# A change to a kernel

A Trainium2 kernel in raw Bass. Each change is traced through the code before it is run; then its result is given, and at the end why.

## The inputs

From the reference program:

~~~python
kernel_name = 'mk_cond_resid_d2_seqx_r2_fb6e60'
~~~

The reference program's inputs, by name, type and shape:

~~~text
x: float32 [8, 512, 512]
cond_1024: float32 [8, 512]
L0_cond_Wx: float32 [512, 2048]
L0_cond_Wh: float32 [512, 2048]
L0_cond_b: float32 [2048]
L1_cond_conv_b: float32 [512]
L1_cond_Wp: float32 [512, 128]
L1_cond_bp: float32 [128]
L1_cond_Ws: float32 [512, 64]
L1_cond_bs: float32 [64]
L1_cond_A_log: float32 [64]
L1_cond_dt_log: float32 [64]
L1_cond_Wo: float32 [64, 512]
L1_cond_bo: float32 [512]
~~~

## The kernel

This version passes the check below. Parts that the changes do not touch are left out, as marked.

~~~python
import concourse.bass as bass
from concourse import mybir
from contextlib import ExitStack
def lstm_ssm_kernel(nc: bass.Bass, x, cond, Wx, Wh, b, conv_b, Wp, bp, Ws, bs, A_log, dt_log, Wo, bo, out):
    f32 = mybir.dt.float32
    f32r = mybir.dt.float32r
    f16 = mybir.dt.float16
    bf16 = mybir.dt.bfloat16
    i32 = mybir.dt.int32
    ALU = mybir.AluOpType
    ACT = mybir.ActivationFunctionType
    NB, T, D, H, G, N = 8, 512, 512, 512, 4, 64
    KC = D // 128
    TB = 32
    NBLK = T // TB
    COLS = NB * TB
    TAPS = 8
    HALO = (TAPS - 1) * NB
    ROW = HALO + COLS
    TT = TB // 2
    NG = T // TT
    TS = 8
    SC = 4096.0
    XR = 4
    HS = 4
    SERIES = 7
    ctx = ExitStack()
    with ctx:
        def sb(name, shape, dt=f32):
            return ctx.enter_context(nc.sbuf_tensor(name, shape, dt))
        def bank(name):
            return ctx.enter_context(nc.psum_tensor(name, [128, 512], f32))
        def sem(name):
            return ctx.enter_context(nc.semaphore(name))
# ... lines 35 to 44 left out
        yt = sb("yt", [128, XR, KC, ROW])
        h32 = sb("h32", [128, KC, HS, NB])
# ... lines 47 to 49 left out
        ot = sb("ot", [128, 2, D])
# ... lines 51 to 54 left out
        woa = sb("woa", [N + 1, D])
# ... lines 56 to 60 left out
        ident = sb("ident", [128, 128])
        diag = sb("diag", [128, 128])
        ones = sb("ones", [128, 128], f32r)
        top = sb("top", [128, 8])
# ... lines 65 to 76 left out
        w2 = sb("w2", [N, COLS])
# ... lines 78 to 80 left out
        ys = sb("ys", [N + 1, 2, COLS])
# ... lines 82 to 84 left out
        scratch = nc.dram_tensor("xw_rows", [2, KC, 128, 512], f32, kind="Internal").ap()
        rec = [bank("recA"), bank("recB")]
        pw = [bank("pw0"), bank("pw1")]
# ... lines 88 to 90 left out
        po = bank("po")
# ... lines 92 to 99 left out
        s_out = [sem(f"s_out{i}") for i in range(2)]
        s_zero, s_ident = sem("s_zero"), sem("s_ident")
        s_os = [sem(f"s_os{q}") for q in range(2)]
        s_h32 = [sem(f"s_h32{q}") for q in range(2)]
        s_rec = [sem(f"s_rec{q}") for q in range(2)]
        s_xtr, s_xmm = sem("s_xtr"), sem("s_xmm")
        s_umm, s_bcmm, s_omm, s_cbmm = sem("s_umm"), sem("s_bcmm"), sem("s_omm"), sem("s_cbmm")
        s_vt, s_st, s_bits, s_top, s_raw = (sem(n) for n in ("s_vt", "s_st", "s_bits", "s_top", "s_raw"))
        s_tr = [sem(f"s_tr{q}") for q in range(2)]
        s_add = [sem(f"s_add{q}") for q in range(2)]
# ... lines 110 to 115 left out
        s_yadd, s_halo, s_wpk, s_cb = sem("s_yadd"), sem("s_halo"), sem("s_wpk"), sem("s_cb")
# ... lines 117 to 120 left out
        s_dtv, s_drive, s_scan, s_ys = sem("s_dtv"), sem("s_drive"), sem("s_scan"), sem("s_ys")
        s_tg = [sem(f"s_tg{q}") for q in range(2)]
        s_tc = [sem(f"s_tc{q}") for q in range(2)]
        s_seed = [sem(f"s_seed{q}") for q in range(2)]
        s_whi, s_whi_d = sem("s_whi"), sem("s_whi_d")
        s_xev, s_wev, s_oev = sem("s_xev"), sem("s_wev"), sem("s_oev")
        s_abs, s_pos, s_ssig, s_ct, s_usb = (sem(n) for n in ("s_abs", "s_pos", "s_ssig", "s_ct", "s_usb"))
        convb_col = lambda c: vecT[:, 16 + c:17 + c]
        cond_col = lambda k, c: vecT[:, 20 + 4 * k + c:21 + 4 * k + c]
# ... lines 130 to 135 left out
        def steps_of(a, m, i):
            return a[:, TB * m + TT * i:TB * m + TT * i + TT, :]
        brow = [xs[z:z + 1, :, :].rearrange("p c n -> p (c n)") for z in (0, 32)]
        def tile_bank(g, c):
            return (pw[0], pw[1], pu, po)[c] if g == 0 else pw[c % 2]
        rawx = [xs[:, :, :].rearrange("p c n -> p (c n)"),
                yt[:, 2:4, :, :].rearrange("p m k r -> p (m k r)")[:, 0:G * H],
                wlo[:, 0:2, :, :].rearrange("p k c f -> p (k c f)").bitcast(f32),
                wlo[:, 2:4, :, :].rearrange("p k c f -> p (k c f)").bitcast(f32)]
        rawm = [r.rearrange("p (g c j u) -> p c j g u", g=G, c=KC, j=4) for r in rawx]
        WX = (2, 0, 3, 1)
        def due(t, first, rate, count):
            return range(max(0, (t - first) * rate), min(count, (t - first + 1) * rate))
        LAST = NBLK - 2
        pieces = [(n, 0, TB) for n in range(NBLK - 1)] + [(NBLK - 1, a, e) for a, e in ((0, 16), (16, 32))]
        NP = len(pieces)
        pieces_of = {n: [i for i, p in enumerate(pieces) if p[0] == n] for n in range(NBLK)}
        MANY = (4, 6, 12)
        EARLY = 8
        def span(i):
            n, a, e = pieces[i]
            return n, a, e, NB * (e - a)
        def conv_order(i):
            n, a, e, cols = span(i)
            if i < NP - 1:
                return [(c, k, a, e) for k in range(TAPS) for c in range(KC)]
            reach = [min(e, e - HS + TAPS - 1 - k) for k in range(TAPS)]
            return ([(c, k, a, reach[k]) for k in range(TAPS) for c in range(KC)] +
                    [(c, k, reach[k], e) for k in range(TAPS) for c in range(KC) if reach[k] < e])
        def rcp_parts(key):
            return 1 if key < 2 or span(key - 2)[3] <= COLS // 2 else 4
        rcp_count = [sum(rcp_parts(f) for f in range(key + 1)) for key in range(NP + 2)]
        def soft_order(key):
            return ["abs", "pos", "sig"], ["den"] + ["rcp"] * rcp_parts(key) + ["w", "w2", "top"] + ["term"] * SERIES + ["sum"]
        def post_order(i):
            on_act, on_dve = soft_order(i + 2)
            return ["u"] + on_act + ["c"] + on_dve + ["drive"] + ["scan"] * NB + ["ys"]
        par_order = sum(soft_order(0), []) + ["dtv"] + sum(soft_order(1), []) + ["dtv", "decay"]
        PAR = (6, 3)
        WPK = (14, 2)
        CB = 24
        def x_base(g):
            return TT * (g - 2) + 1
        def ev_when(g):
            return x_base(g) + KC - 1
        dve_load = [0.0] * (2 * T)
        for t in range(HS - 1, T, HS):
            dve_load[t] += 0.2
        for g in range(2, NG):
            for part in range(2):
                dve_load[ev_when(g) + 2 + part] += 0.34
        DVE_COST = {"den": 0.33, "rcp": 0.46, "w": 0.34, "w2": 0.34, "top": 0.34, "term": 0.44, "sum": 0.44,
                    "drive": 0.44, "scan": 0.2, "ys": 0.35}
        conv_when, post_at, u_when, out_when = {}, {}, {}, {}
        begin = T - TB + 1
        for i, (n, a, e) in enumerate(pieces):
            jobs = len(conv_order(i))
            if i < LAST:
                base = TB * n + TB
                slow = i < LAST - 2
                conv_when[i] = [(0, 6, base + 5, 2), (6, jobs, base + 8, 1)] if slow else [(0, jobs, base + 5, 2)]
                u_when[i] = [base + z for z in ((31, 32, 33, 34) if slow else (19, 20, 21, 22))]
                slot = max(conv_when[i][-1][2] + (jobs - conv_when[i][-1][0] - 1) // conv_when[i][-1][3], u_when[i][-1]) + 1
                room = 0.65 if n < NBLK - 5 else 0.9
                post_at[i] = []
                for name in post_order(i):
                    if name == "den":
                        slot += 1
                    while name in DVE_COST and dve_load[slot] + DVE_COST[name] > room:
                        slot += 1
                    dve_load[slot] += DVE_COST.get(name, 0.0)
                    post_at[i].append(slot)
                out_when[n, 0] = (slot + 1, slot + 2, slot + 3)
                out_when[n, 1] = (slot + 4, slot + 5, slot + 6)
                continue
            many = MANY[i - LAST]
            slot = max(begin + 1, TB * n + e)
            if i == NP - 1:
                conv_when[i] = [(0, KC * TAPS, T - HS, EARLY), (KC * TAPS, jobs, T, jobs)]
                u_when[i] = [T] * KC
                slot = T + 1
            else:
                rate = (3, 5)[i - LAST]
                conv_when[i] = [(0, jobs, slot, rate)]
                u_when[i] = [slot + 1] * KC
                slot += (jobs - 1) // rate + 1
            begin = slot
            post_at[i] = [begin + j // many for j in range(len(post_order(i)))]
            slot = begin + (len(post_order(i)) - 1) // many + 2
            if i == LAST:
                out_when[n, 0] = (slot, slot + 1, slot + 2)
                out_when[n, 1] = (slot + 3, slot + 4, slot + 5)
            elif a < TT <= e:
                out_when[n, 0] = (slot, slot + 1, slot + 1)
        out_when[NBLK - 1, 1] = (T + 1, slot, slot)
        END = slot + 1
        pe_load = [0.0] * (END + 1)
# ... lines 233 to 238 left out
        for when in out_when.values():
# ... lines 240 to 259 left out
        def tiles_done(t):
            return [(g, c) for g, c, k, part in project_at[t] if (k, part) == (KC - 1, 3)]
        block = ctx.enter_context(nc.Block())
        @block.sync
        def _(sync):
            def load_x(g):
                sync.wait_ge(s_xtr, g - 1)
                if g == 2:
                    sync.wait_ge(s_bits, 2)
                sync.dma_start(xn[:, g % 2, :], steps_of(x, g // 2, g % 2)).then_inc(s_xn[g % 2], 16)
            def rows_out(g, c):
                sync.wait_ge(s_wev, KC * g + c + 1)
                if c == 0 and g >= 2:
                    for z in range(2):
                        sync.wait_ge(s_seedin[z], 256 * (g - 1))
                sync.dma_start(scratch[g % 2, c, :, :], xs[:, c, :]).then_inc(s_rows[c], 16)
            def rows_back(g, c, z):
                if c == 0:
                    if 2 * g + z >= 2:
                        sync.wait_ge(s_seed[1], TS * (2 * g + z - 1))
                    else:
                        sync.wait_ge(s_whi, z + 1)
                        sync.wait_ge(s_wlo, z + 1)
                sync.wait_ge(s_rows[c], 16 * (g + 1))
                back = scratch[g % 2, c, :, :].rearrange("(t q) (j f) -> j q t f", q=2 * NB, j=4)
                for j in range(4):
                    sync.dma_start(seed[32 * j:32 * j + 2 * NB, z, :, c // 2, 128 * (c % 2):128 * (c % 2) + 128],
                                   back[j, :, TS // 2 * z:TS // 2 * z + TS // 2, :]).then_inc(s_seedin[z], 16)
# ... lines 288 to 319 left out
            for t in range(END):
# ... lines 321 to 330 left out
                for n in range(NBLK):
                    for i in range(2):
                        if out_when[n, i][2] == t:
                            sync.wait_ge(s_oev, 2 * n + i + 1)
                            sync.dma_start(steps_of(out, n, i).rearrange("b t d -> t b d"),
                                           ot[:, i, :]).then_inc(s_out[i], 16)
            for i in range(2):
                sync.wait_ge(s_out[i], 16 * NBLK)
        @block.gpsimd
        def _(pool):
            pool.memset(ident[:, :], 0.0).then_inc(s_zero, 1)
            pool.wait_ge(s_zero, 1)
            pool.affine_select(out=ident[:, :], in_=ident[:, :], compare_op=ALU.not_equal, fill=1.0, base=0,
# ... lines 344 to 350 left out
            for t in range(T):
                pool.wait_ge(s_tg[0], t + 1)
                pool.tensor_scalar(osc[0][:, :], act[0][:, 2, :], 1.0, SC, ALU.add, ALU.mult).then_inc(s_os[0], 1)
                for q in range(2):
                    pool.wait_ge(s_tc[q], t + 1)
# ... lines 356 to 362 left out
        def _(pe):
            def x_transpose(g, k):
                if k == 0:
                    pe.wait_ge(s_xn[g % 2], 16 * (g // 2 + 1))
                    if g:
                        pe.wait_ge(s_xev, g)
                ins = pe.transpose(px[:, 128 * k:128 * k + 128], xn[:, g % 2, 128 * k:128 * k + 128], ident[:, :])
                if k == KC - 1:
                    ins.then_inc(s_xtr, 1)
# ... lines 372 to 387 left out
            def first_project():
                pe.wait_ge(s_smT, 1)
                pe.wait_ge(s_xev, 1)
                for at, k in enumerate(WX):
# ... lines 392 to 394 left out
                    for c in range(KC):
                        ins = pe.matmul(tile_bank(0, c)[:, :], yt[:, 0, k, HALO:HALO + 128], rawm[k][:, c, :, :, :],
                                        start=(at == 0), stop=False)
                        if c == KC - 1:
                            ins.then_inc(s_raw, 1)
                        if at == KC - 1:
                            x_project(0, c, k, 3)
            def recur(t, half, k):
                if half == 0 and k % 2 == 0:
                    pe.wait_ge(s_h[k // 2], t + 1)
                if k == 0:
                    pe.wait_ge(s_seed[half], t + 1)
                for h in (h0b if t == 0 else [hb[(t - 1) % 2]]):
                    for w in (whi, wlo):
# ... lines 409 to 413 left out
                if k == KC - 1:
                    ins.then_inc(s_rec[half], 1)
            def y_u(i, k):
                n, a, e, cols = span(i)
                if k == 0:
                    pe.wait_ge(s_yadd, (TB * n + e - 1) // HS + 1)
                    if i:
                        pe.wait_ge(s_usb, i)
                    else:
                        pe.wait_ge(s_wev, KC)
                for z in range(2):
                    some = slice(z * cols // 2, z * cols // 2 + cols // 2)
                    src = yt[:, n % XR, k, HALO + NB * a:HALO + NB * e]
                    ins = pe.matmul(pu[N * z:N * z + N, some], ws[:, k, :], src[:, some],
                                    start=(k == 0), stop=(k == KC - 1))
                if k == KC - 1:
                    ins.then_inc(s_umm, 1)
            def conv_bias():
                pe.wait_ge(s_late, 16 * 6)
                pe.wait_ge(s_vecT, 1)
                for c in range(KC):
                    ins = pe.matmul(pbc[:, 0:1], wp[:, c, :], convb_col(c), start=(c == 0), stop=(c == KC - 1))
                ins.then_inc(s_cbmm, 1)
            def conv(i, j):
                n, a, e, cols = span(i)
                order = conv_order(i)
                c, k, lo, hi = order[j]
                if j == 0:
                    if i == 0:
                        pe.wait_ge(s_cb, 2)
                        pe.wait_ge(s_wpk, TAPS * KC)
                    else:
                        pe.wait_ge(s_ct, i)
                    pe.wait_ge(s_halo, n + 1)
                last = hi - 1 + k - (TAPS - 1)
                if last >= 0:
                    pe.wait_ge(s_yadd, (TB * n + last) // HS + 1)
                ins = pe.matmul(pbc[:, NB * (lo - a):NB * (hi - a)], wpk[:, k, c, :],
                                yt[:, n % XR, c, NB * (lo + k):NB * (hi + k)],
                                start=(j == 0), stop=(j == len(order) - 1), skip_group_check=True)
                if j == len(order) - 1:
                    ins.then_inc(s_bcmm, 1)
            def o_residual(n, i, c):
                if c == 0:
                    pe.wait_ge(s_yadd, (TB * n + TT * i + TT - 1) // HS + 1)
                    if (n, i) != (0, 0):
                        pe.wait_ge(s_oev, 2 * n + i)
                    else:
                        pe.wait_ge(s_wev, KC)
                pe.matmul(po[:, 128 * c:128 * c + 128], yt[:, n % XR, c, HALO + 128 * i:HALO + 128 * i + 128],
                          ident[:, :], start=(c == 0), stop=False, is_transpose=True)
            def o_matmul(n, i, z):
                if z == 0:
                    pe.wait_ge(s_ys, 1 + max(p for p in pieces_of[n] if pieces[p][1] < TT * i + TT))
                half = slice(D // 2 * z, D // 2 * z + D // 2)
                ins = pe.matmul(po[:, half], ys[:, n % 2, 128 * i:128 * i + 128], woa[:, half],
                                start=False, stop=(z == 1))
                if z == 1:
                    ins.then_inc(s_omm, 1)
            def beside(t):
                for i in range(NP):
                    for k in range(KC):
                        if u_when[i][k] == t:
                            y_u(i, k)
                    for lo, hi, first, rate in conv_when[i]:
                        for j in due(t, first, rate, hi - lo):
                            conv(i, lo + j)
                for n in range(NBLK):
                    for i in range(2):
                        if out_when[n, i][0] == t:
                            for c in range(KC):
                                o_residual(n, i, c)
                        for z in range(2):
                            if out_when[n, i][1 + z] == t:
                                o_matmul(n, i, z)
                for g in range(2, NG):
                    for k in range(KC):
                        if x_base(g) + k == t:
                            x_transpose(g, k)
                for g, c, k, part in project_at[t]:
                    x_project(g, c, k, part)
# ... lines 495 to 525 left out
        def _(act_eng):
# ... lines 527 to 545 left out
            def x_rows(g, c):
                act_eng.wait_ge(s_xmm, KC * g + c + 1)
                if g == 0 and c == 0:
                    act_eng.wait_ge(s_wxl, 2)
                if g:
                    act_eng.wait_ge(s_rows[c], 16 * g)
                dst = xs[:, c, :].rearrange("p (j g u) -> p j g u", j=4, g=G)
                src = tile_bank(g, c)[:, :].rearrange("p (j g u) -> p j g u", j=4, g=G)
                act_eng.activation(dst[:, :, 0:3, :], src[:, :, 0:3, :], ACT.Copy)
                act_eng.activation(dst[:, :, 3, :], src[:, :, 3, :], ACT.Copy, scale=2.0).then_inc(s_wev, 1)
            def seeds(t, q):
                if t % TS == 0 and q == 0:
                    act_eng.wait_ge(s_seedin[t // TS % 2], 256 * (t // TT + 1))
                act_eng.activation(rec[q][:, 0:256], seed[:, t // TS % 2, t % TS // 2, q, :],
                                   ACT.Copy, scale=mask[:, t % 2:t % 2 + 1]).then_inc(s_seed[q], 1)
            def soft(key, name, src, bias, cols):
                if name == "abs":
                    act_eng.activation(av[:, 0:cols], src, ACT.Abs, bias=bias).then_inc(s_abs, 1)
                elif name == "pos":
                    act_eng.activation(sp[:, 0:cols], src, ACT.Relu, bias=bias).then_inc(s_pos, 1)
                elif name == "sig":
                    act_eng.wait_ge(s_abs, key + 1)
                    act_eng.activation(sg[:, 0:cols], av[:, 0:cols], ACT.Sigmoid, scale=-1.0).then_inc(s_ssig, 1)
            def post(i, name):
                n, a, e, cols = span(i)
                half = cols // 2
                if name == "u":
                    act_eng.wait_ge(s_umm, i + 1)
                    if i:
                        act_eng.wait_ge(s_scan, i)
                    else:
                        act_eng.wait_ge(s_dtv, 2)
                        act_eng.wait_ge(s_late, 16 * 6)
                    act_eng.activation(us[:, 0:half], pu[0:N, 0:half], ACT.Identity, bias=smT[:, 2:3])
                    act_eng.activation(us[:, half:cols], pu[N:2 * N, half:cols], ACT.Identity,
                                       bias=smC[N:2 * N, 1:2]).then_inc(s_usb, 1)
                elif name == "c":
                    if i:
                        act_eng.wait_ge(s_ys, i)
                    act_eng.activation(ct[:, 0:cols], pbc[N:2 * N, 0:cols], ACT.Tanh,
                                       bias=smC[N:2 * N, 0:1]).then_inc(s_ct, 1)
                else:
                    if name == "abs":
                        act_eng.wait_ge(s_bcmm, i + 1)
                    soft(i + 2, name, pbc[0:N, 0:cols], smT[:, 0:1], cols)
            def param(j):
                key = 0 if j < par_order.index("dtv") else 1
                col = (4, 3)[key]
                if par_order[j] == "abs":
                    if key:
                        act_eng.wait_ge(s_dtv, 1)
                    else:
                        act_eng.wait_ge(s_smT, 1)
                soft(key, par_order[j], smT[:, col:col + 1], 0.0, 1)
            def o_store(n, i):
                act_eng.wait_ge(s_omm, 2 * n + i + 1)
                if n:
                    act_eng.wait_ge(s_out[i], 16 * n)
                act_eng.activation(ot[:, i, :], po[:, :], ACT.Copy).then_inc(s_oev, 1)
            def beside(t):
                for i in range(NP):
                    order = post_order(i)
                    for j in range(len(order)):
                        if post_at[i][j] == t:
                            post(i, order[j])
                for j in due(t, *PAR, len(par_order)):
                    param(j)
                for n in range(NBLK):
                    for i in range(2):
                        if out_when[n, i][2] == t:
                            o_store(n, i)
                for g in range(2, NG):
                    for part in range(2):
                        if ev_when(g) + part == t:
                            x_evacuate(g, part)
                for g, c in tiles_done(t):
                    x_rows(g, c)
            def gates(t, q):
                act_eng.wait_ge(s_add[q], t + 1)
                act_eng.activation(act[q][:, 0:G, :].rearrange("p g n -> p (g n)"),
                                   pre[q][:, :, :, :].rearrange("p g c b -> p (g c b)"), ACT.Tanh, scale=gain).then_inc(s_tg[q], 1)
            def opened(t):
                act_eng.wait_ge(s_tg[1], t + 1)
                act_eng.activation(osc[1][:, :], act[1][:, 2, :], ACT.Copy, bias=SC, scale=SC).then_inc(s_os[1], 1)
            def tanh_c(t, q):
                act_eng.wait_ge(s_c[q], t + 2)
                act_eng.activation(tc[q][:, :], act[q][:, 4, :], ACT.Tanh, scale=0.5).then_inc(s_tc[q], 1)
            def wx_high(k):
                act_eng.wait_ge(s_wx[k], 16)
                act_eng.activation(wxh[:, k, :], rawx[k], ACT.Copy).then_inc(s_wxh, 1)
            def wh_high(k):
                dst = whi[:, k, :, :].rearrange("p c (g u) -> p g c u", g=G)
                src = wst[k].rearrange("p (g c u) -> p g c u", g=G, u=32)
                act_eng.activation(dst[:, 0:3, :, :], src[:, 0:3, :, :], ACT.Copy, scale=scale[:, 0:1])
                act_eng.activation(dst[:, 3, :, :], src[:, 3, :, :], ACT.Copy, scale=top[:, 7:8]).then_inc(s_whi, 1)
# ... lines 641 to 677 left out
        def _(dve):
            def x_low(g, part):
                m, i = g // 2, g % 2
                if part == 0:
                    dve.wait_ge(s_xev, g + 1)
                    if g >= 2:
                        dve.wait_ge(s_xmm, KC * (g - 1))
                ks = slice(2 * part, 2 * part + 2)
                ins = dve.tensor_tensor(xl[:, g % 2, ks, :], yt[:, m % XR, ks, HALO + 128 * i:HALO + 128 * i + 128],
                                        xh[:, g % 2, ks, :].bitcast(f32), ALU.subtract)
                if part:
                    ins.then_inc(s_xlow, 1)
            def wx_low(k):
                dve.wait_ge(s_wxh, WX.index(k) + 1)
                dve.tensor_tensor(wxl[:, k, :], rawx[k], wxh[:, k, :].bitcast(f32), ALU.subtract).then_inc(s_wxl, 1)
            SCALES = ((slice(0, 3), scale[:, 0:1]), (slice(3, 4), top[:, 7:8]))
            def wh_high(k):
                for some, by in SCALES:
                    ins = dve.tensor_scalar(whi[:, k, :, :].rearrange("p c (g u) -> p g c u", g=G)[:, some, :, :],
                                            wst[k].rearrange("p (g c u) -> p g c u", g=G, u=32)[:, some, :, :],
                                            by, None, ALU.mult)
                ins.then_inc(s_whi_d, 1)
# ... lines 700 to 717 left out
            def open_(t, q):
                dve.wait_ge(s_rec[q], t + 1)
                dve.transpose(tr[q][:, :, :, :, :].rearrange("p c g z b -> p (c g z b)"),
                              rec[q][:, 0:256]).then_inc(s_tr[q], 1)
            def add(t, q):
                dve.wait_ge(s_tr[q], t + 1)
                dve.tensor_tensor(pre[q][:, :, :, :].rearrange("p g c b -> p c g b"), tr[q][:, :, :, 0, :],
                                  tr[q][:, :, :, 1, :], ALU.add).then_inc(s_add[q], 1)
            def product(t, q):
                dve.wait_ge(s_tg[q], t + 1)
                dve.scalar_tensor_tensor(prod[q][:, :, :], act[q][:, 0:2, :], 1.0, act[q][:, 3:5, :],
                                         ALU.add, ALU.mult).then_inc(s_prod[q], 1)
            def cell(t, q):
                dve.wait_ge(s_prod[q], t + 1)
                dve.scalar_tensor_tensor(act[q][:, 4, :], prod[q][:, 1, :], 0.5, prod[q][:, 0, :],
                                         ALU.mult, ALU.add).then_inc(s_c[q], 1)
            def high(t, q):
                dve.wait_ge(s_tc[q], t + 1)
                dve.wait_ge(s_os[q], t + 1)
                dve.tensor_tensor(hb[t % 2][:, 2 * q:2 * q + 2, 0:NB], osc[q][:, :].rearrange("p (c b) -> p c b", c=2),
                                  tc[q][:, :].rearrange("p (c b) -> p c b", c=2), ALU.mult).then_inc(s_hh[q], 1)
            def low(t, q):
                dve.wait_ge(s_h32[q], t + 1)
                dve.wait_ge(s_hh[q], t + 1)
                dve.tensor_tensor(hb[t % 2][:, 2 * q:2 * q + 2, NB:2 * NB], h32[:, 2 * q:2 * q + 2, t % HS, :],
                                  hb[t % 2][:, 2 * q:2 * q + 2, 0:NB], ALU.subtract).then_inc(s_h[q], 1)
            def output(t):
                n = t // TB
                if t == HS - 1:
                    dve.wait_ge(s_raw, KC)
                if t % TB == HS - 1:
                    dve.wait_ge(s_xlow, 2 * n + 1)
                at = HALO + NB * (t % TB - HS + 1)
                y = yt[:, n % XR, :, at:at + HS * NB]
                dve.scalar_tensor_tensor(y, h32[:, :, :, :].rearrange("p k s b -> p k (s b)"), 0.5 / SC, y,
                                         ALU.mult, ALU.add).then_inc(s_yadd, 1)
            def y_halo(n):
                if n == 0:
                    dve.memset(yt[:, 0, :, 0:HALO], 0.0).then_inc(s_halo, 1)
                    return
                dve.wait_ge(s_yadd, TB * n // HS)
                dve.tensor_copy(yt[:, n % XR, :, 0:HALO], yt[:, (n - 1) % XR, :, COLS:ROW]).then_inc(s_halo, 1)
            def scaled(j):
                k, c = j // KC, j % KC
                if j == 0:
                    dve.wait_ge(s_late, 16 * 6)
                dve.tensor_scalar(wpk[:, k, c, :], wp[:, c, :], cond_col(k, c), None, ALU.mult).then_inc(s_wpk, 1)
            def bias_sum():
                dve.wait_ge(s_cbmm, 1)
                dve.tensor_tensor(smT[:, 0:1], smT[:, 0:1], pbc[0:N, 0:1], ALU.add).then_inc(s_cb, 1)
                dve.tensor_tensor(smC[N:2 * N, 0:1], smC[N:2 * N, 0:1], pbc[N:2 * N, 0:1], ALU.add).then_inc(s_cb, 1)
            def soft(key, name, z, cols):
                S = lambda a: a[:, 0:cols]
                if name == "den":
                    dve.wait_ge(s_ssig, key + 1)
                    dve.tensor_scalar(S(av), S(sg), -1.0, 2.0, ALU.mult, ALU.add).then_inc(s_den, 1)
                elif name == "rcp":
                    some = slice(z * cols // rcp_parts(key), (z + 1) * cols // rcp_parts(key))
                    dve.wait_ge(s_den, key + 1)
                    dve.reciprocal(acc[:, some], av[:, some]).then_inc(s_rcp, 1)
                elif name == "w":
                    dve.wait_ge(s_rcp, rcp_count[key])
                    dve.tensor_tensor(S(sg), S(sg), S(acc), ALU.mult).then_inc(s_w, 1)
                elif name == "w2":
                    dve.wait_ge(s_w, key + 1)
                    dve.tensor_tensor(S(w2), S(sg), S(sg), ALU.mult).then_inc(s_w2, 1)
                elif name == "top":
                    dve.wait_ge(s_w2, key + 1)
                    dve.tensor_scalar(S(acc), S(w2), 1.0 / (2 * SERIES + 1), None, ALU.mult).then_inc(s_ser, 1)
                elif name == "term":
                    i = SERIES - 1 - z
                    dve.wait_ge(s_ser, (SERIES + 1) * key + 1 + z)
                    dve.scalar_tensor_tensor(S(acc), S(acc), 1.0 / (2 * i + 1), S(w2) if i else S(sg),
                                             ALU.add, ALU.mult).then_inc(s_ser, 1)
                elif name == "sum":
                    dve.wait_ge(s_ser, (SERIES + 1) * (key + 1))
                    dve.wait_ge(s_pos, key + 1)
                    dve.scalar_tensor_tensor(S(sp), S(acc), 2.0, S(sp), ALU.mult, ALU.add).then_inc(s_sp, 1)
            def post(i, name, z):
                n, a, e, cols = span(i)
                if name == "drive":
                    dve.wait_ge(s_sp, i + 3)
                    dve.wait_ge(s_usb, i + 1)
                    dve.scalar_tensor_tensor(sp[:, 0:cols], sp[:, 0:cols], dtv[:, 0:1], us[:, 0:cols],
                                             ALU.mult, ALU.mult).then_inc(s_drive, 1)
                elif name == "scan":
                    if z == 0:
                        dve.wait_ge(s_drive, i + 1)
                    init = 0.0
                    if i:
                        before = pieces[i - 1][2] - pieces[i - 1][1]
                        init = st[:, (i - 1) % 2, before - 1, z:z + 1]
                    ins = dve.tensor_tensor_scan(st[:, i % 2, 0:e - a, z], dec[:, 0:e - a], sp[:, z:cols:NB], init,
                                                 ALU.mult, ALU.add)
                    if z == NB - 1:
                        ins.then_inc(s_scan, 1)
                elif name == "ys":
                    dve.wait_ge(s_scan, i + 1)
                    dve.wait_ge(s_ct, i + 1)
                    if n >= 2:
                        dve.wait_ge(s_omm, 2 * (n - 2) + 2)
                    dve.tensor_tensor(ys[0:N, n % 2, NB * a:NB * e], ct[:, 0:cols],
                                      st[:, i % 2, 0:e - a, :].rearrange("p t b -> p (t b)"),
                                      ALU.mult).then_inc(s_ys, 1)
                else:
                    soft(i + 2, name, z, cols)
            def param(j):
                key = 0 if j <= par_order.index("dtv") else 1
                name = par_order[j]
                if name == "dtv":
                    dve.wait_ge(s_sp, key + 1)
                    dve.tensor_copy(dtv[:, key:key + 1], sp[:, 0:1]).then_inc(s_dtv, 1)
                elif name == "decay":
                    dve.wait_ge(s_dtv, 2)
                    dve.tensor_tensor(decay[:, :], dtv[:, 0:1], dtv[:, 1:2], ALU.mult).then_inc(s_dec, 1)
                    dve.wait_ge(s_dec, 2)
                    dve.tensor_scalar(decay[:, :], decay[:, :], -1.0, 1.0, ALU.mult, ALU.add).then_inc(s_dec, 1)
                    dve.wait_ge(s_dec, 3)
                    dve.tensor_scalar(dec[:, :], dec[:, :], decay[:, 0:1], None, ALU.mult).then_inc(s_dec, 1)
                else:
                    z = par_order[:j].count(name) - key * (SERIES if name == "term" else 1)
                    soft(key, name, z, 1)
            def beside(t):
                if (t + 1) % TB == 0 and t + 1 < T:
                    y_halo((t + 1) // TB)
                for i in range(NP):
                    order = post_order(i)
                    for j in range(len(order)):
                        if post_at[i][j] == t:
                            post(i, order[j], order[:j].count(order[j]))
                for g in range(2, NG):
                    for part in range(2):
                        if ev_when(g) + 2 + part == t:
                            x_low(g, part)
                for j in due(t, *PAR, len(par_order)):
                    param(j)
                for j in due(t, *WPK, TAPS * KC):
                    scaled(j)
                if t == CB + 1:
                    bias_sum()
            dve.memset(ys[N:N + 1, :, :], 1.0).then_inc(s_ones, 1)
            dve.memset(dec[:, :], 1.0).then_inc(s_dec, 1)
            for q in range(2):
                dve.memset(act[q][:, 4, :], 0.0).then_inc(s_c[q], 1)
# ... lines 862 to 865 left out
            dve.tensor_reduce(diag[:, 0:16], ident[:, :].rearrange("p (q b) -> p q b", b=NB),
                              mybir.AxisListType.X, ALU.max).then_inc(s_mask, 1)
            dve.wait_ge(s_mask, 1)
            for z in range(2):
                dve.tensor_reduce(mask[:, z:z + 1], diag[:, z:16:4], mybir.AxisListType.X, ALU.max).then_inc(s_mask, 1)
            def largest(k):
                dve.wait_ge(s_wh[k], 16)
                dve.tensor_reduce(top[:, k:k + 1], wst[k], mybir.AxisListType.X, ALU.max,
                                  apply_absolute_value=True).then_inc(s_max, 1)
            largest(0)
            largest(1)
# ... lines 877 to 931 left out
            for t in range(END):
                if t < T:
# ... lines 934 to 940 left out
                    high(t, 0)
                    cell(t, 1)
                    low(t, 0)
                    high(t, 1)
                    low(t, 1)
                    if (t + 1) % HS == 0:
                        output(t)
                beside(t)
_INS = ['x', 'cond_1024', 'L0_cond_Wx', 'L0_cond_Wh', 'L0_cond_b', 'L1_cond_conv_b', 'L1_cond_Wp', 'L1_cond_bp',
        'L1_cond_Ws', 'L1_cond_bs', 'L1_cond_A_log', 'L1_cond_dt_log', 'L1_cond_Wo', 'L1_cond_bo']
_OUTS = [((8, 512, 512), 'float32')]
def kernel(**inputs):
# ... lines 953 to 958 left out
    for name in _INS:
        a = _np.ascontiguousarray(inputs[name])
        arrays[f"in_{name}_dram"] = a
        args.append(nc.dram_tensor(f"in_{name}_dram", a.shape, _mybir.dt.from_np(a.dtype), kind="ExternalInput").ap())
    for i, (shape, dtype) in enumerate(_OUTS):
        dt = _mybir.dt.from_np(_np.dtype(dtype))
        args.append(nc.dram_tensor(f"out_{i}_dram", shape, dt, kind="ExternalOutput").ap())
# ... lines 966 to 970 left out
~~~

## The check

Each version is built for the chip and then run in the instruction-level simulator with its race detector on. The run must end, and the outputs must be finite and agree with the reference within bounds. A version can fail by a data race, a semaphore race, a deadlock, NaN or inf, wrong values, a read of memory that it has not written, or a refusal by the build. The simulator fills memory that was never written with NaN and refuses most reads of bytes that still belong to an earlier tile.

## Change 1, to the kernel above

~~~diff
--- before.py
+++ after.py
@@ -1,3 +1,4 @@
+import math
 import concourse.bass as bass
 from concourse import mybir
 from contextlib import ExitStack
@@ -103,7 +104,7 @@
         s_h32 = [sem(f"s_h32{q}") for q in range(2)]
         s_rec = [sem(f"s_rec{q}") for q in range(2)]
         s_xtr, s_xmm = sem("s_xtr"), sem("s_xmm")
-        s_umm, s_bcmm, s_omm, s_cbmm = sem("s_umm"), sem("s_bcmm"), sem("s_omm"), sem("s_cbmm")
+        s_umm, s_bcmm, s_omm, s_omm0, s_cbmm = (sem(n) for n in ("s_umm", "s_bcmm", "s_omm", "s_omm0", "s_cbmm"))
         s_vt, s_st, s_bits, s_top, s_raw = (sem(n) for n in ("s_vt", "s_st", "s_bits", "s_top", "s_raw"))
         s_tr = [sem(f"s_tr{q}") for q in range(2)]
         s_add = [sem(f"s_add{q}") for q in range(2)]
@@ -123,7 +124,7 @@
         s_tc = [sem(f"s_tc{q}") for q in range(2)]
         s_seed = [sem(f"s_seed{q}") for q in range(2)]
         s_whi, s_whi_d = sem("s_whi"), sem("s_whi_d")
-        s_xev, s_wev, s_oev = sem("s_xev"), sem("s_wev"), sem("s_oev")
+        s_xev, s_wev, s_oev, s_oev_d = sem("s_xev"), sem("s_wev"), sem("s_oev"), sem("s_oev_d")
         s_abs, s_pos, s_ssig, s_ct, s_usb = (sem(n) for n in ("s_abs", "s_pos", "s_ssig", "s_ct", "s_usb"))
         convb_col = lambda c: vecT[:, 16 + c:17 + c]
         cond_col = lambda k, c: vecT[:, 20 + 4 * k + c:21 + 4 * k + c]
@@ -138,6 +139,10 @@
         brow = [xs[z:z + 1, :, :].rearrange("p c n -> p (c n)") for z in (0, 32)]
         def tile_bank(g, c):
             return (pw[0], pw[1], pu, po)[c] if g == 0 else pw[c % 2]
+        def out_cols(n, i, z):
+            if (n, i) == (NBLK - 1, 1):
+                return (po, pw[0])[z][:, 0:D // 2]
+            return po[:, D // 2 * z:D // 2 * z + D // 2]
         rawx = [xs[:, :, :].rearrange("p c n -> p (c n)"),
                 yt[:, 2:4, :, :].rearrange("p m k r -> p (m k r)")[:, 0:G * H],
                 wlo[:, 0:2, :, :].rearrange("p k c f -> p (k c f)").bitcast(f32),
@@ -150,8 +155,9 @@
         pieces = [(n, 0, TB) for n in range(NBLK - 1)] + [(NBLK - 1, a, e) for a, e in ((0, 16), (16, 32))]
         NP = len(pieces)
         pieces_of = {n: [i for i, p in enumerate(pieces) if p[0] == n] for n in range(NBLK)}
-        MANY = (4, 6, 12)
         EARLY = 8
+        def adds(step):
+            return step // HS + 1 + (step == T - 1)
         def span(i):
             n, a, e = pieces[i]
             return n, a, e, NB * (e - a)
@@ -159,17 +165,20 @@
             n, a, e, cols = span(i)
             if i < NP - 1:
                 return [(c, k, a, e) for k in range(TAPS) for c in range(KC)]
-            reach = [min(e, e - HS + TAPS - 1 - k) for k in range(TAPS)]
-            return ([(c, k, a, reach[k]) for k in range(TAPS) for c in range(KC)] +
-                    [(c, k, reach[k], e) for k in range(TAPS) for c in range(KC) if reach[k] < e])
+            reach = [[a] * TAPS] + [[min(e, known + TAPS - k) for k in range(TAPS)] for known in (e - HS - 1, e - 2, e - 1)]
+            return [(c, k, reach[z][k], reach[z + 1][k]) for z in range(3) for k in range(TAPS) for c in range(KC)
+                    if reach[z][k] < reach[z + 1][k]]
         def rcp_parts(key):
-            return 1 if key < 2 or span(key - 2)[3] <= COLS // 2 else 4
+            if key < 2 or key == NP + 1:
+                return 1
+            return span(key - 2)[3] * 4 // COLS
         rcp_count = [sum(rcp_parts(f) for f in range(key + 1)) for key in range(NP + 2)]
         def soft_order(key):
-            return ["abs", "pos", "sig"], ["den"] + ["rcp"] * rcp_parts(key) + ["w", "w2", "top"] + ["term"] * SERIES + ["sum"]
+            return ["abs", "sig", "pos"], ["den"] + ["rcp"] * rcp_parts(key) + ["w", "w2", "top"] + ["term"] * SERIES + ["sum"]
         def post_order(i):
             on_act, on_dve = soft_order(i + 2)
-            return ["u"] + on_act + ["c"] + on_dve + ["drive"] + ["scan"] * NB + ["ys"]
+            on_act = ["u"] + on_act if i < NP - 1 else on_act + ["u"]
+            return on_act + ["c"] + on_dve + ["drive"] + ["scan"] * NB + ["ys"]
         par_order = sum(soft_order(0), []) + ["dtv"] + sum(soft_order(1), []) + ["dtv", "decay"]
         PAR = (6, 3)
         WPK = (14, 2)
@@ -184,10 +193,10 @@
         for g in range(2, NG):
             for part in range(2):
                 dve_load[ev_when(g) + 2 + part] += 0.34
-        DVE_COST = {"den": 0.33, "rcp": 0.46, "w": 0.34, "w2": 0.34, "top": 0.34, "term": 0.44, "sum": 0.44,
+        DVE_COST = {"den": 0.3, "rcp": 0.46, "w": 0.34, "w2": 0.34, "top": 0.3, "term": 0.44, "sum": 0.44,
                     "drive": 0.44, "scan": 0.2, "ys": 0.35}
         conv_when, post_at, u_when, out_when = {}, {}, {}, {}
-        begin = T - TB + 1
+        amid = [0] * (2 * T)
         for i, (n, a, e) in enumerate(pieces):
             jobs = len(conv_order(i))
             if i < LAST:
@@ -195,38 +204,45 @@
                 slow = i < LAST - 2
                 conv_when[i] = [(0, 6, base + 5, 2), (6, jobs, base + 8, 1)] if slow else [(0, jobs, base + 5, 2)]
                 u_when[i] = [base + z for z in ((31, 32, 33, 34) if slow else (19, 20, 21, 22))]
-                slot = max(conv_when[i][-1][2] + (jobs - conv_when[i][-1][0] - 1) // conv_when[i][-1][3], u_when[i][-1]) + 1
                 room = 0.65 if n < NBLK - 5 else 0.9
-                post_at[i] = []
-                for name in post_order(i):
-                    if name == "den":
+            elif i < NP - 1:
+                conv_when[i] = [(0, jobs, TB * n + e + 1, (3, 6)[i - LAST])]
+                u_when[i] = [TB * n + e + 2] * KC
+                room = 1.2
+            else:
+                conv_when[i] = [(0, KC * TAPS, T - HS, EARLY), (KC * TAPS, jobs - KC, T - 1, jobs), (jobs - KC, jobs, T, KC)]
+                u_when[i] = [T + 1] * KC
+                post_at[i] = [T + 1] * len(post_order(i))
+                continue
+            slot = max(conv_when[i][-1][2] + (jobs - conv_when[i][-1][0] - 1) // conv_when[i][-1][3], u_when[i][-1]) + 1
+            if i == NP - 2:
+                slot = max(slot, post_at[i - 1][-1] + 1)
+            post_at[i] = []
+            for name in post_order(i):
+                if name in ("sig", "den"):
+                    slot += 1
+                if name in DVE_COST and i < LAST:
+                    while dve_load[slot] + DVE_COST[name] > room:
                         slot += 1
-                    while name in DVE_COST and dve_load[slot] + DVE_COST[name] > room:
-                        slot += 1
-                    dve_load[slot] += DVE_COST.get(name, 0.0)
-                    post_at[i].append(slot)
+                    dve_load[slot] += DVE_COST[name]
+                elif name in DVE_COST:
+                    cost = DVE_COST[name] if e - a == TB or name == "scan" else 0.3
+                    short = cost < 0.31
+                    while not (short and slot % 1 and not amid[int(slot)] or
+                               slot % 1 == 0 and dve_load[int(slot)] + cost <= room):
+                        slot += 0.5
+                    if slot % 1:
+                        amid[int(slot)] = 1
+                    else:
+                        dve_load[int(slot)] += cost
+                post_at[i].append(slot)
+            slot = math.ceil(slot)
+            if i <= LAST:
                 out_when[n, 0] = (slot + 1, slot + 2, slot + 3)
                 out_when[n, 1] = (slot + 4, slot + 5, slot + 6)
-                continue
-            many = MANY[i - LAST]
-            slot = max(begin + 1, TB * n + e)
-            if i == NP - 1:
-                conv_when[i] = [(0, KC * TAPS, T - HS, EARLY), (KC * TAPS, jobs, T, jobs)]
-                u_when[i] = [T] * KC
-                slot = T + 1
             else:
-                rate = (3, 5)[i - LAST]
-                conv_when[i] = [(0, jobs, slot, rate)]
-                u_when[i] = [slot + 1] * KC
-                slot += (jobs - 1) // rate + 1
-            begin = slot
-            post_at[i] = [begin + j // many for j in range(len(post_order(i)))]
-            slot = begin + (len(post_order(i)) - 1) // many + 2
-            if i == LAST:
-                out_when[n, 0] = (slot, slot + 1, slot + 2)
-                out_when[n, 1] = (slot + 3, slot + 4, slot + 5)
-            elif a < TT <= e:
-                out_when[n, 0] = (slot, slot + 1, slot + 1)
+                out_when[n, 0] = (slot + 1, slot + 2, slot + 3)
+        slot = max(T + 2, max(max(when) for when in out_when.values()) + 1)
         out_when[NBLK - 1, 1] = (T + 1, slot, slot)
         END = slot + 1
         pe_load = [0.0] * (END + 1)
@@ -331,6 +347,8 @@
                 for n in range(NBLK):
                     for i in range(2):
                         if out_when[n, i][2] == t:
+                            if (n, i) == (NBLK - 1, 1):
+                                sync.wait_ge(s_oev_d, 1)
                             sync.wait_ge(s_oev, 2 * n + i + 1)
                             sync.dma_start(steps_of(out, n, i).rearrange("b t d -> t b d"),
                                            ot[:, i, :]).then_inc(s_out[i], 16)
@@ -416,7 +434,7 @@
             def y_u(i, k):
                 n, a, e, cols = span(i)
                 if k == 0:
-                    pe.wait_ge(s_yadd, (TB * n + e - 1) // HS + 1)
+                    pe.wait_ge(s_yadd, adds(TB * n + e - 1))
                     if i:
                         pe.wait_ge(s_usb, i)
                     else:
@@ -447,7 +465,7 @@
                     pe.wait_ge(s_halo, n + 1)
                 last = hi - 1 + k - (TAPS - 1)
                 if last >= 0:
-                    pe.wait_ge(s_yadd, (TB * n + last) // HS + 1)
+                    pe.wait_ge(s_yadd, adds(TB * n + last))
                 ins = pe.matmul(pbc[:, NB * (lo - a):NB * (hi - a)], wpk[:, k, c, :],
                                 yt[:, n % XR, c, NB * (lo + k):NB * (hi + k)],
                                 start=(j == 0), stop=(j == len(order) - 1), skip_group_check=True)
@@ -455,21 +473,26 @@
                     ins.then_inc(s_bcmm, 1)
             def o_residual(n, i, c):
                 if c == 0:
-                    pe.wait_ge(s_yadd, (TB * n + TT * i + TT - 1) // HS + 1)
+                    pe.wait_ge(s_yadd, adds(TB * n + TT * i + TT - 1))
                     if (n, i) != (0, 0):
                         pe.wait_ge(s_oev, 2 * n + i)
                     else:
                         pe.wait_ge(s_wev, KC)
-                pe.matmul(po[:, 128 * c:128 * c + 128], yt[:, n % XR, c, HALO + 128 * i:HALO + 128 * i + 128],
-                          ident[:, :], start=(c == 0), stop=False, is_transpose=True)
+                if (n, i) == (NBLK - 1, 1) and c == 2:
+                    pe.wait_ge(s_wev, KC * NG)
+                pe.matmul(out_cols(n, i, c // 2)[:, 128 * (c % 2):128 * (c % 2) + 128],
+                          yt[:, n % XR, c, HALO + 128 * i:HALO + 128 * i + 128],
+                          ident[:, :], start=(c == 0 or c == 2 and (n, i) == (NBLK - 1, 1)), stop=False, is_transpose=True)
             def o_matmul(n, i, z):
                 if z == 0:
                     pe.wait_ge(s_ys, 1 + max(p for p in pieces_of[n] if pieces[p][1] < TT * i + TT))
                 half = slice(D // 2 * z, D // 2 * z + D // 2)
-                ins = pe.matmul(po[:, half], ys[:, n % 2, 128 * i:128 * i + 128], woa[:, half],
-                                start=False, stop=(z == 1))
+                ins = pe.matmul(out_cols(n, i, z), ys[:, n % 2, 128 * i:128 * i + 128], woa[:, half],
+                                start=False, stop=(z == 1 or (n, i) == (NBLK - 1, 1)))
                 if z == 1:
                     ins.then_inc(s_omm, 1)
+                elif (n, i) == (NBLK - 1, 1):
+                    ins.then_inc(s_omm0, 1)
             def beside(t):
                 for i in range(NP):
                     for k in range(KC):
@@ -569,11 +592,11 @@
             def post(i, name):
                 n, a, e, cols = span(i)
                 half = cols // 2
+                if i and name == post_order(i)[0]:
+                    act_eng.wait_ge(s_scan, i)
                 if name == "u":
                     act_eng.wait_ge(s_umm, i + 1)
-                    if i:
-                        act_eng.wait_ge(s_scan, i)
-                    else:
+                    if i == 0:
                         act_eng.wait_ge(s_dtv, 2)
                         act_eng.wait_ge(s_late, 16 * 6)
                     act_eng.activation(us[:, 0:half], pu[0:N, 0:half], ACT.Identity, bias=smT[:, 2:3])
@@ -598,9 +621,13 @@
                         act_eng.wait_ge(s_smT, 1)
                 soft(key, par_order[j], smT[:, col:col + 1], 0.0, 1)
             def o_store(n, i):
-                act_eng.wait_ge(s_omm, 2 * n + i + 1)
                 if n:
                     act_eng.wait_ge(s_out[i], 16 * n)
+                if (n, i) == (NBLK - 1, 1):
+                    act_eng.wait_ge(s_omm0, 1)
+                    act_eng.activation(ot[:, i, 0:D // 2], out_cols(n, i, 0), ACT.Copy).then_inc(s_oev, 1)
+                    return
+                act_eng.wait_ge(s_omm, 2 * n + i + 1)
                 act_eng.activation(ot[:, i, :], po[:, :], ACT.Copy).then_inc(s_oev, 1)
             def beside(t):
                 for i in range(NP):
@@ -743,6 +770,12 @@
                                   hb[t % 2][:, 2 * q:2 * q + 2, 0:NB], ALU.subtract).then_inc(s_h[q], 1)
             def output(t):
                 n = t // TB
+                if t >= T - 2:
+                    first, some = (T - HS, HS - 1) if t == T - 2 else (T - 1, 1)
+                    y = yt[:, n % XR, :, HALO + NB * (first % TB):HALO + NB * (first % TB + some)]
+                    dve.scalar_tensor_tensor(y, h32[:, :, first % HS:first % HS + some, :].rearrange("p k s b -> p k (s b)"),
+                                             0.5 / SC, y, ALU.mult, ALU.add).then_inc(s_yadd, 1)
+                    return
                 if t == HS - 1:
                     dve.wait_ge(s_raw, KC)
                 if t % TB == HS - 1:
@@ -821,6 +854,10 @@
                                       ALU.mult).then_inc(s_ys, 1)
                 else:
                     soft(i + 2, name, z, cols)
+            def last_columns():
+                dve.wait_ge(s_omm, 2 * NBLK)
+                dve.wait_ge(s_out[1], 16 * (NBLK - 1))
+                dve.tensor_copy(ot[:, 1, D // 2:D], out_cols(NBLK - 1, 1, 1)).then_inc(s_oev_d, 1)
             def param(j):
                 key = 0 if j <= par_order.index("dtv") else 1
                 name = par_order[j]
@@ -837,14 +874,16 @@
                 else:
                     z = par_order[:j].count(name) - key * (SERIES if name == "term" else 1)
                     soft(key, name, z, 1)
+            def posts(when):
+                for i in range(NP):
+                    order = post_order(i)
+                    for j in range(len(order)):
+                        if post_at[i][j] == when:
+                            post(i, order[j], order[:j].count(order[j]))
             def beside(t):
                 if (t + 1) % TB == 0 and t + 1 < T:
                     y_halo((t + 1) // TB)
-                for i in range(NP):
-                    order = post_order(i)
-                    for j in range(len(order)):
-                        if post_at[i][j] == t:
-                            post(i, order[j], order[:j].count(order[j]))
+                posts(t)
                 for g in range(2, NG):
                     for part in range(2):
                         if ev_when(g) + 2 + part == t:
@@ -855,6 +894,8 @@
                     scaled(j)
                 if t == CB + 1:
                     bias_sum()
+                if t == out_when[NBLK - 1, 1][2]:
+                    last_columns()
             dve.memset(ys[N:N + 1, :, :], 1.0).then_inc(s_ones, 1)
             dve.memset(dec[:, :], 1.0).then_inc(s_dec, 1)
             for q in range(2):
@@ -941,9 +982,10 @@
                     high(t, 0)
                     cell(t, 1)
                     low(t, 0)
+                    posts(t - 0.5)
                     high(t, 1)
                     low(t, 1)
-                    if (t + 1) % HS == 0:
+                    if (t + 1) % HS == 0 or t == T - 2:
                         output(t)
                 beside(t)
 _INS = ['x', 'cond_1024', 'L0_cond_Wx', 'L0_cond_Wh', 'L0_cond_b', 'L1_cond_conv_b', 'L1_cond_Wp', 'L1_cond_bp',
~~~

### Trace

1. Hunks in order.
 - `import math`; semaphores `s_omm0`, `s_oev_d`; `out_cols` (banks `po`, `pw[0]`).
 - `MANY` goes; `adds(step)` counts `s_yadd`.
 - `conv_order` of the last piece gets three passes; `rcp_parts`; ACT order becomes abs, sig, pos, with `u` later in the last piece.
 - The scheduler is rewritten: half slots, `amid`, new `conv_when`, `u_when`, `post_at`, `out_when`, END.
 - sync waits on `s_oev_d`. PE: waits through `adds`; `o_residual` and `o_matmul` split over two banks.
 - ACT: the `s_scan` wait moves to a piece's first op; `o_store` stores half at the end.
 - DVE: `output` splits at T-2 and T-1; `last_columns`; `posts`, also called with `t - 0.5`.

2. Count of `s_yadd`. Outputs at t=3,7,...,507 give 127. The guard `(t + 1) % HS == 0 or t == T - 2` adds t=510 (steps 508 to 510) and t=511 (step 511): 128 and 129. `adds(510)` = 127+1 = 128; `adds(511)` = 127+1+1 = 129; `adds(507)` = 127. These agree. At 510 the slice is h32 slots 0:3 and yt columns 280:304; at 511 it is slot 3 and 304:312. Both follow `low(t,0)` and `low(t,1)`, which waited on `s_h32[q]` at t+1. The pool's step-511 write goes to slot 3, away from the read of slots 0:3.

3. Last conv (piece 16, a=16, e=32). The known steps are 27, 30, 31. Pass 0 ends at min(32, 35-k): 32 for k≤3, then 31, 30, 29, 28, which is 32 jobs. Pass 1 ends at min(32, 38-k): k=4 takes 31:32, k=5 30:32, k=6 29:32, k=7 28:31, which is 16 jobs. Pass 2 is k=7, 31:32, 4 jobs. Total 52, with every (tap, column) covered once. `conv_when` gives 0..31 at t=508..511 by eight, 32..47 at 511, 48..51 at 512. Does a read outrun its data? Pass 1, k=7 has `last` = 30+7-7 = 30, waits for 128 and reads up to column 8*38=304, exactly where the step-511 write begins. Pass 2 waits for 129. The only `start` is job 0, which writes 128 output partitions and all 128 columns, so later partial jobs accumulate, as the Trainium skill's PSUM page describes for set bits.

4. Reordered soft chain. `den` overwrites `av` after `s_ssig`, and sig is `av`'s last ACT reader. `pos` now comes after sig; its consumer `sum` waits for `s_pos` at key+1. For the parameters, key 1 `abs` waits for `s_dtv` 1, so the later pos cannot overwrite `sp` early. For i>0 the first op waits for `s_scan` i: u for most pieces, abs for piece 16. That scan follows all uses of av, sg and acc, and drive's use of us; sp's last reader is the scan itself. In piece 16 `u` still precedes `c`, and drive waits for `s_usb` 17.

5. `rcp_parts`: pieces 0..14 give 4, piece 15 gives 128*4//256=2, and key 18 (NP+1) gives 1. `rcp_count` and `post_order` both use the function, so `w` waits for the right count.

6. Slow pieces by hand, t relative to 32n+64. Start 3: u, abs 3; sig, pos, c 4; den 5; rcp 8, 9, 10, 12 (11 would reach 0.66); w 13; w2, top 14; terms 15..21; sum 24; drive 25; scans 25..28; ys 29. The next piece starts at 35, so there is no interleaving. Outputs are (30,31,32), (33,34,35). Could the later finish block the reuse of yt[n%4]? ACT evacuation for block n+4 starts at `ev_when` = 36 relative, and the last o_matmul is at 35. `x_evacuate` is left out, but the PE work it could need comes at an earlier t. `conv` of the next piece starts at relative 5, after c at 4.

7. Transition. Piece 11 starts at 419 with room 0.9 and ends at 435; piece 12 starts at 439 and ends at 453; piece 13 runs 471 to 485. These stay ordered.

8. Half slots. Could one fall where `posts(t - 0.5)`, only inside `if t < T`, never runs? Piece 14: conv 481..491, start 492, sig 493, den 494, rcp 494, 495, 495, 496, w and w2 496, top 496.5, terms 497..500, sum 500, drive 501, scans 501 ×3, 501.5, 502 ×4, ys 502. Piece 15: conv 497..502, start max(503, 503); c 504, den, rcp, rcp, w 505, w2 505.5, top and three terms 506, a term 506.5, three terms 507, sum 507.5, drive and four scans 508, one 508.5, three 509, ys 509. The greatest half slot is 508.5, below the limit 510.5. ACT names all sit on integers, because ys of piece 14 costs 0.35 and cannot be short. `posts(508.5)` runs in iteration 509 before `beside(509)`, so order holds.

9. Tail for a cycle. out_when: (14,0)=(503,504,505), (14,1)=(506,507,508), (15,0)=(510,511,512), (15,1)=(513,514,514); END=515. At 513 PE does y_u(16), needing `s_yadd` 129 and `s_usb` 16, then o_residual(15,1), needing `s_oev` 31 from ACT's store at 512. That store needs `s_omm` 31 from PE at 512, which needed `s_ys` 16 from DVE at 509. ACT at 513 needs `s_bcmm` 17 (PE 512), `s_umm` 17 (PE before its residual), `s_ys` 16. DVE at 513 needs ACT 513. PE at 514 needs `s_ys` 17. Every edge points to earlier work. conv(16) at 508 needs `s_ct` 16 from ACT at 504.

10. Last tile's banks. c=0,1 transpose into po columns 0:256; c=2 waits for `s_wev` KC*NG=128, the count after the last `x_rows`, so pw[0] has no reader or writer left, and starts a group there. o_matmul z=0 closes po and raises `s_omm0`; z=1 closes pw[0] and raises `s_omm` to 32. ACT reads po after `s_omm0` while PE may write pw[0]: different banks, so the Trainium skill's PSUM collision rule is not met. DVE reads pw[0] after `s_omm` 32. Both wait for `s_out[1]` 240 before writing separate halves of ot[:,1], and sync waits for `s_oev_d` 1 and `s_oev` 32. `last_columns` fires at t=514, inside END. A DVE fp32 copy from PSUM to SBUF is legal.

11. Other waits. ys for n=15 needs `s_omm` 28, met at 491; piece 16 writes columns 128:256 while (15,0) reads 0:128. The scan of piece 16 takes `before`=16 and st[:,1,15], after ys(15) waited for `s_scan` 16. The left-out PE load lines consume the new tables; their effect on `project_at` cannot be read here.

12. Forecast: no fault followed. The riskiest access is the conv read of yt up to column 304 beside the split output write, closed by `pe.wait_ge(s_yadd, adds(TB * n + last))`. The residual risk is the unseen `project_at` lines and the one-step margin in step 6.

Verdict before the run: it passes the check (chance of passing: 86 in 100).

### Result

The version passed the check. It also gave the right result on a Trainium2 chip.

## Why change 1 passed

A near version deadlocked:

~~~text
DeadlockException: Deadlock detected!
simulate(): machine quiescent with 25 timeline(s) still parked — deadlock:
  core 0 I-1856: parked on SemWait { wait: SyncWait { sync_type: semaphore, id: 194, ant_name: Some("s_oev"), wait_mode: sem_ge_imm, wait_value: Some(29), wait_reg: None }, receive_overhead_ns: 0 }
  core 0 I-44212: parked on SemWait { wait: SyncWait { sync_type: semaphore, id: 199, ant_name: Some("s_ct"), wait_mode: sem_ge_imm, wait_value: Some(16), wait_reg: None }, receive_overhead_ns: 12 }
[cut]
~~~

From that version to this one (the hunks that bear on the fault; 3 others are left out):

~~~diff
--- before.py
+++ after.py
@@ -193,8 +194,8 @@
             for part in range(2):
                 dve_load[ev_when(g) + 2 + part] += 0.34
-        DVE_COST = {"den": 0.33, "rcp": 0.46, "w": 0.34, "w2": 0.34, "top": 0.34, "term": 0.44, "sum": 0.44,
+        DVE_COST = {"den": 0.3, "rcp": 0.46, "w": 0.34, "w2": 0.34, "top": 0.3, "term": 0.44, "sum": 0.44,
                     "drive": 0.44, "scan": 0.2, "ys": 0.35}
         conv_when, post_at, u_when, out_when = {}, {}, {}, {}
-        begin = T - TB + 1
+        amid = [0] * (2 * T)
         for i, (n, a, e) in enumerate(pieces):
             jobs = len(conv_order(i))
@@ -206,8 +207,7 @@
                 room = 0.65 if n < NBLK - 5 else 0.9
             elif i < NP - 1:
-                rate = (3, 5)[i - LAST]
-                conv_when[i] = [(0, jobs, max(begin, TB * n + e) + 1, rate)]
-                u_when[i] = [max(begin, TB * n + e) + 2] * KC
-                room = 1.0
+                conv_when[i] = [(0, jobs, TB * n + e + 1, (3, 6)[i - LAST])]
+                u_when[i] = [TB * n + e + 2] * KC
+                room = 1.2
             else:
                 conv_when[i] = [(0, KC * TAPS, T - HS, EARLY), (KC * TAPS, jobs - KC, T - 1, jobs), (jobs - KC, jobs, T, KC)]
@@ -218,13 +218,24 @@
             if i == NP - 2:
                 slot = max(slot, post_at[i - 1][-1] + 1)
-            part = 0.3 + 0.7 * (e - a) / TB
             post_at[i] = []
             for name in post_order(i):
                 if name in ("sig", "den"):
                     slot += 1
-                while name in DVE_COST and dve_load[slot] + part * DVE_COST[name] > room:
-                    slot += 1
-                dve_load[slot] += part * DVE_COST.get(name, 0.0)
+                if name in DVE_COST and i < LAST:
+                    while dve_load[slot] + DVE_COST[name] > room:
+                        slot += 1
+                    dve_load[slot] += DVE_COST[name]
+                elif name in DVE_COST:
+                    cost = DVE_COST[name] if e - a == TB or name == "scan" else 0.3
+                    short = cost < 0.31
+                    while not (short and slot % 1 and not amid[int(slot)] or
+                               slot % 1 == 0 and dve_load[int(slot)] + cost <= room):
+                        slot += 0.5
+                    if slot % 1:
+                        amid[int(slot)] = 1
+                    else:
+                        dve_load[int(slot)] += cost
                 post_at[i].append(slot)
+            slot = math.ceil(slot)
             if i <= LAST:
                 out_when[n, 0] = (slot + 1, slot + 2, slot + 3)
@@ -232,5 +243,4 @@
             else:
                 out_when[n, 0] = (slot + 1, slot + 2, slot + 3)
-            begin = slot
         slot = max(T + 2, max(max(when) for when in out_when.values()) + 1)
         out_when[NBLK - 1, 1] = (T + 1, slot, slot)
~~~

The deciding place is conv job 0 of piece 16. `conv_when[i] = [(0, KC * TAPS, T - HS, EARLY)` puts it on PE at t=508, where `pe.wait_ge(s_ct, i)` asks for 16: piece 15's `c` on ACT. ACT must reach that op without the steps PE issues after 508.

Here `conv_when[i] = [(0, jobs, TB * n + e + 1, (3, 6)[i - LAST])]` and the fuller slots finish piece 14 at 502. Piece 15's convs take 497 to 502, and its `c` falls at 504.

The near version used `max(begin, TB * n + e) + 1`, with `begin = slot` carried over, and room 1.0. Recounted by hand (slots not printed by a run): piece 13 ends at 485, piece 14's convs take 486 to 496, and its scans and `ys` run on to 510. Piece 15's convs then start no earlier than 511, behind conv(16) in PE's own stream. PE waits for a `c` whose matmuls it has not issued.

The message agrees: I-44212 is parked on `s_ct` 16. I-1856, on `s_oev` 29, is likely sync's wait for store (14,0), scheduled after 508. The rule is from the code: a wait's increment must not depend on work the same engine issues later.

The trace in hindsight. The forecast was right. Step 9 decided it, with "conv(16) at 508 needs `s_ct` 16 from ACT at 504", resting on the slots of step 8, which recount correctly (502 and 509 as last slots). Step 7 is false in "ends at 435": piece 11's last scans and its `ys` fall at 434; the order it concludes is unaffected. The pass settles the doubt in step 12 about the left-out `project_at` lines for the simulator, and the chip run gave the right result. Step 6 is too broad in "the PE work it could need comes at an earlier t": `x_base(g) + k == t` puts the last transpose (k = 3) at `ev_when(g)` itself, the same t; PE's reads of the old block do come earlier, and those are what its question about reuse turns on. Step 11 left the effect of the PE load lines open.

To carry over. When a static timetable for several in-order engines is repacked, compute the slot of each producer and of the wait that needs it, and check that no engine waits for work it issues itself only later, above all where one start time is fixed, like `T - HS`, and others slide.
